# A change to a kernel

A Trainium2 kernel in raw Bass. Each change is traced through the code before it is run; then its result is given, and at the end why.

## The inputs

From the reference program:

~~~python
kernel_name = 'mk_lm_tower_d2_tok_ids512_r4_d45d56'
~~~

The reference program's inputs, by name, type and shape:

~~~text
x: int32 [16, 128]
L0_tok_E: float32 [30522, 128]
L0_tok_Wq: float32 [128, 16]
L0_tok_bq: float32 [16]
L0_tok_Wk: float32 [128, 16]
L0_tok_bk: float32 [16]
L0_tok_Wv: float32 [128, 16]
L0_tok_bv: float32 [16]
L0_tok_Wo: float32 [128, 128]
L0_tok_bo: float32 [128]
L0_tok_ln_g: float32 [128]
L0_tok_ln_b: float32 [128]
L0_tok_W1: float32 [128, 512]
L0_tok_b1: float32 [512]
L0_tok_W2: float32 [512, 128]
L0_tok_b2: float32 [128]
L0_attn_ip_w: float32 [128, 128]
L0_attn_ip_b: float32 [128]
L0_attn_fw_ln_g: float32 [2, 128]
L0_attn_fw_ln_b: float32 [2, 128]
L0_attn_fw_slow_w: float32 [2, 1544, 128]
L0_attn_fw_out_w: float32 [2, 128, 512]
L0_attn_ff_ln_g: float32 [128]
L0_attn_ff_ln_b: float32 [128]
L0_attn_ff_w1: float32 [512, 128]
L0_attn_ff_b1: float32 [512]
L0_attn_ff_w2: float32 [128, 512]
L0_attn_ff_b2: float32 [128]
L0_ffn_ln_in_g: float32 [128]
L0_ffn_ln_in_b: float32 [128]
L0_ffn_router_w: float32 [128, 16]
L0_ffn_router_b: float32 [16]
L0_ffn_ew1: float32 [16, 128, 512]
L0_ffn_eb1: float32 [16, 512]
L0_ffn_ew2: float32 [16, 512, 128]
L0_ffn_eb2: float32 [16, 128]
L0_ffn_sw1: float32 [128, 256]
L0_ffn_sb1: float32 [256]
L0_ffn_sw2: float32 [256, 128]
L0_ffn_sb2: float32 [128]
L0_ffn_ff_ln_g: float32 [128]
L0_ffn_ff_ln_b: float32 [128]
L0_ffn_ff_w1: float32 [128, 512]
L0_ffn_ff_b1: float32 [512]
L0_ffn_ff_w2: float32 [512, 128]
L0_ffn_ff_b2: float32 [128]
L1_attn_in_proj_w: float32 [3, 512, 128]
L1_attn_conv_w: float32 [3, 256, 4]
L1_attn_conv_b: float32 [3, 256]
L1_attn_x_proj_w: float32 [3, 64, 256]
L1_attn_dt_proj_w: float32 [3, 256, 32]
L1_attn_dt_proj_b: float32 [3, 256]
L1_attn_A_log: float32 [3, 256, 16]
L1_attn_D_param: float32 [3, 256]
L1_attn_out_proj_w: float32 [3, 128, 256]
L1_attn_ln_g: float32 [3, 128]
L1_attn_ln_b: float32 [3, 128]
L1_attn_lstm_w_ih: float32 [2, 256, 128]
L1_attn_lstm_w_hh: float32 [2, 256, 64]
L1_attn_lstm_b_ih: float32 [2, 256]
L1_attn_lstm_b_hh: float32 [2, 256]
L1_attn_fusion_w: float32 [128, 256]
L1_attn_fusion_b: float32 [128]
L1_ffn_gate_w: float32 [64, 128]
L1_ffn_w1: float32 [64, 128, 64]
L1_ffn_w3: float32 [64, 128, 64]
L1_ffn_w2: float32 [64, 64, 128]
L1_ffn_sw1: float32 [128, 128]
L1_ffn_sw3: float32 [128, 128]
L1_ffn_sw2: float32 [128, 128]
~~~

## The kernel

This version passes the check below. Parts that the changes do not touch are left out, as marked.

~~~python
import numpy as np
from contextlib import ExitStack
import concourse.bass as bass
from concourse import mybir
from concourse.bass import ds
FP32 = mybir.dt.float32
BF16 = mybir.dt.bfloat16
U32 = mybir.dt.uint32
ALU = mybir.AluOpType
ACT = mybir.ActivationFunctionType
AX = mybir.AxisListType
P = 128
BATCH = 16
D = 128
GROUPS = 4
GS = BATCH // GROUPS
GT = GS * P
# ... lines 18 to 20 left out
def open_semaphores(nc, names):
    return {n: nc.alloc_semaphore(n) for n in names.split()}
# ... lines 23 to 30 left out
        last = nc.vector.bn_stats(stats[:, j, :], psum[:, j, :])
# ... lines 32 to 35 left out
        last = nc.vector.bn_aggr(moments[:, j, :], stats[:, j, :])
# ... lines 37 to 39 left out
NORM_SEMS = "ln_stats ln_moments ln_var ln_rstd xh_done xT_mm xT_done "
# ... lines 41 to 73 left out
def token_stage(nc, io, m):
# ... lines 75 to 79 left out
    with ExitStack() as mem:
        def sb(name, shape, dt=FP32):
            return mem.enter_context(nc.sbuf_tensor(name, shape, dt))
# ... lines 83 to 118 left out
        ident = m.ident
        n_w = [0]
        with nc.Block() as block:
# ... lines 122 to 147 left out
            def _(act):
# ... lines 149 to 155 left out
                with act.Fori(0, LAYERS) as layer:
                    for g in range(GROUPS):
                        act.wait_ge(s["qk_mm"], layer * 4 + (g + 1))
                        nc.scalar.activation(qT[:, g, :], X[g][0:DH, :], ACT.Identity, bias=bqs[:, 0:1],
                                             scale=0.25).then_inc(s["q_done"], 1)
# ... lines 161 to 169 left out
                    for k in range(2):
                        dst = (h1T, hT)[k]
                        for g in range(GROUPS):
                            act.wait_ge(s["xT_mm"], layer * 8 + (4 * k + g + 1))
                            nc.scalar.activation(dst[:, g, :], X[g][:, :], ACT.Identity, bias=lngb[:, 1:2],
                                                 scale=lngb[:, 0:1]).then_inc((s["h1_ready"], s["ht_ready"])[k], 1)
# ... lines 176 to 292 left out
        def sb(name, shape, dt=FP32):
            return mem.enter_context(nc.sbuf_tensor(name, shape, dt))
# ... lines 295 to 330 left out
def ffn_stage(nc, io, m, tag, w, src, dst, func, extra=()):
# ... lines 332 to 335 left out
        def sb(name, shape, dt=FP32):
            return mem.enter_context(nc.sbuf_tensor(name, shape, dt))
# ... lines 338 to 399 left out
def delta_rule_stage(nc, io, m, w):
# ... lines 401 to 406 left out
    ITEMS = LAYERS * BATCH
# ... lines 408 to 415 left out
    with ExitStack() as mem:
        def sb(name, shape, dt=FP32):
            return mem.enter_context(nc.sbuf_tensor("fw_" + name, shape, dt))
# ... lines 419 to 451 left out
        TURNS = range(ITEMS + LAG)
# ... lines 453 to 460 left out
        with nc.Block() as block:
# ... lines 462 to 498 left out
            def _(pool):
# ... lines 500 to 502 left out
                for g in range(ITEMS // GROUP):
                    pool.wait_ge(s["blocks_in"], 16 * (g + 1))
                    z = Z[:, g % 2]
                    for u in range(1, BLK - 1):
                        rows = BLK - 1 - u
# ... lines 508 to 523 left out
            def _(act):
# ... lines 525 to 554 left out
                for t in TURNS:
# ... lines 556 to 579 left out
                    if feeds(e):
                        act.wait_ge(s["tf_mm"], e + 1)
                        nc.scalar.activation(xfT[:, :], tf_ps, ACT.Identity, bias=w["ffn_gb"][:, 1:2],
                                             scale=w["ffn_gb"][:, 0:1]).then_inc(s["tf_done"], 1)
# ... lines 584 to 604 left out
            def _(dve):
# ... lines 606 to 629 left out
                def normalise(j):
                    if j > 0:
                        dve.wait_ge(s["xT_mm"], j)
                    if j < BATCH:
                        dve.wait_ge(s["rstd_done"], 1 if j < GROUP else 2)
                        mean, scale = mom[:, j, 0:1], rstd[:, j:j + 1]
                    else:
                        dve.wait_ge(s["pair_rstd"], pairs_until(j - 2))
                        mean, scale = pair_mom[:, (j - 2) % ITEMS, 1, 0:1], pair_rstd[:, (j - 2) % ITEMS, 1:2]
# ... lines 639 to 649 left out
                for t in TURNS:
# ... lines 651 to 705 left out
                    if front(b):
                        dve.wait_ge(s["out_mm"], b + 1)
                        to = m.res if b < BATCH else m.h
# ... lines 709 to 714 left out
            def _(pe):
# ... lines 716 to 757 left out
                def right_side(j):
                    if j > 0:
                        pe.wait_ge(s["o_done"], j)
                    for h in range(H):
                        last = nc.tensor.matmul(RU8[:, h, :], XT[:, j % SLOTS, h, :], vb[:, j % LAG, h, :], start=(h == 0), stop=False,
                                                skip_group_check=True)
# ... lines 764 to 846 left out
def attention_stage(nc, io, m):
    with ExitStack() as mem:
        def sb(name, shape, dt=FP32):
            return mem.enter_context(nc.sbuf_tensor("aw_" + name, shape, dt))
# ... lines 851 to 869 left out
DIN, NSTATE, NTAPS, DTR = 256, 16, 4, 32
HALVES = DIN // P
def recurrent_input_stage(nc, io, m):
    s = open_semaphores(nc, NORM_SEMS)
    with ExitStack() as mem:
        def sb(name, shape, dt=FP32):
            return mem.enter_context(nc.sbuf_tensor(name, shape, dt))
# ... lines 877 to 893 left out
GATES, HD = 4, 64
CELL = 3
# ... lines 896 to 907 left out
def mamba_input_stage(nc, io, m, z, layer, src):
    s = open_semaphores(nc, "padded in_mm in_done taps conv_done u_done")
    with ExitStack() as mem:
        def sb(name, shape, dt=FP32):
            return mem.enter_context(nc.sbuf_tensor("mi%d_%s" % (layer, name), shape, dt))
# ... lines 913 to 966 left out
def mamba_step_size_stage(nc, io, m, z, layer):
    s = open_semaphores(nc, "dbl_mm dtin_done hi_done rest_done mid_done split_done dt_mm x_done abs_done exp_done ln_done "
                            "w_done d_done t_done dt_done a_exp dtu_done")
    with ExitStack() as mem:
        def sb(name, shape, dt=FP32):
            return mem.enter_context(nc.sbuf_tensor("ms%d_%s" % (layer, name), shape, dt))
        xw, dw, db = z["xw"], z["dw"], z["db"]
        dtin = sb("dtin", [DTR, GROUPS, GT])
        rest = sb("rest", [32, GROUPS, GT])
        e, w = z["y"], z["dtu"]
        ln = sb("ln", [P, HALVES, BATCH * P])
        with nc.Block() as block:
# ... lines 979 to 994 left out
            def _(act):
                act.wait_ge(m.front_loaded, FRONT_LOADS * (layer + 1))
                nc.scalar.activation(z["a"][:, :, :], z["a_log"][:, :, :], ACT.Exp).then_inc(s["a_exp"], 1)
                for g in range(GROUPS):
                    act.wait_ge(s["dbl_mm"], g + 1)
                    nc.scalar.activation(dtin[:, g, :], m.bank[g][0:DTR, :], ACT.Copy).then_inc(s["dtin_done"], 1)
# ... lines 1001 to 1005 left out
                for f in range(HALVES):
# ... lines 1007 to 1009 left out
                    nc.scalar.activation(e[:, f, :], e[:, f, :], ACT.Exp, scale=-1.0).then_inc(s["exp_done"], 1)
# ... lines 1011 to 1013 left out
            def _(dve):
# ... lines 1015 to 1017 left out
                for g in range(GROUPS):
                    dve.wait_ge(s["dbl_mm"], g + 1)
                    nc.vector.tensor_copy(z["bc"][32:64, g, :], m.bank[g][32:64, :]).then_inc(s["hi_done"], 1)
                    dve.wait_ge(s["hi_done"], g + 1)
                    nc.vector.tensor_tensor(rest[:, g, :], m.bank[g][32:64, :], z["bc"][32:64, g, :], ALU.subtract).then_inc(s["rest_done"], 1)
                    dve.wait_ge(s["rest_done"], g + 1)
                    nc.vector.tensor_copy(z["bc"][0:32, g, :], rest[:, g, :]).then_inc(s["mid_done"], 1)
                    dve.wait_ge(s["mid_done"], g + 1)
                    nc.vector.tensor_tensor(z["bc"][64:96, g, :], rest[:, g, :], z["bc"][0:32, g, :], ALU.subtract).then_inc(s["split_done"], 1)
                dve.wait_ge(s["split_done"], GROUPS)
                for f in range(HALVES):
                    dve.wait_ge(s["exp_done"], f + 1)
                    nc.vector.tensor_scalar(w[:, f, :], e[:, f, :], 1.0, -1.0, ALU.add, ALU.add).then_inc(s["w_done"], 1)
# ... lines 1031 to 1036 left out
                    nc.vector.tensor_tensor(w[:, f, :], ln[:, f, :], e[:, f, :], ALU.add).then_inc(s["t_done"], 1)
                    dve.wait_ge(s["t_done"], f + 1)
                    nc.vector.scalar_tensor_tensor(out=z["dt"][:, f, :], in0=z["dt"][:, f, :], scalar=0.0, in1=w[:, f, :], op0=ALU.max,
                                                   op1=ALU.add).then_inc(s["dt_done"], 1)
                dve.wait_ge(s["dt_done"], HALVES)
            @block.gpsimd
            def _(pool):
                for f in range(HALVES):
                    pool.wait_ge(s["dt_done"], f + 1)
                    nc.gpsimd.tensor_tensor(z["dtu"][:, f, :], z["dt"][:, f, :], z["u"][:, f, :], ALU.mult).then_inc(s["dtu_done"], 1)
                pool.wait_ge(s["dtu_done"], HALVES)
    close_semaphores(nc, s)
# ... lines 1049 to 1081 stand in the diff
                if layer < 2:
# ... lines 1083 to 1200 stand in the diff
        w, gb = z["wo"], z["gb"]
        n = norm_buffers(sb, "mo%d" % layer)
        bank4 = [k.rearrange("p (j c) -> p j c", j=GS) for k in m.bank]
        with nc.Block() as block:
            @block.gpsimd
            def _(pool):
                norm_pool(nc, pool, n, m, s, 0)
            @block.scalar
            def _(act):
                act.wait_ge(m.back_loaded, BACK_LOADS * (layer + 1))
                norm_scale(nc, act, lambda g: m.mT[:, g, :], lambda g: m.bank[2 * g], gb, s, 0)
# ... lines 1212 to 1227 stand in the diff
                            nc.tensor.matmul(bank4[2 * g + 1][:, j, :], z["y"][:, f, cols], w[:, f, :], start=(f == 0), stop=False)
                        last = nc.tensor.matmul(bank4[2 * g + 1][:, j, :], src[:, g, j * P:(j + 1) * P], m.ident, start=False, stop=True)
                    last.then_inc(s["out_mm"], 1)
                norm_transpose(nc, pe, lambda g: bank4[2 * g], n, m, s, 0)
    close_semaphores(nc, s)
def lstm_input_stage(nc, io, m, r):
    s = open_semaphores(nc, "w_in scaled bias_done g_mm g_done")
    with ExitStack() as mem:
        def sb(name, shape, dt=FP32):
            return mem.enter_context(nc.sbuf_tensor("ls_" + name, shape, dt))
        wih = sb("wih", [P, 2, GATES * HD])
        bias = sb("bias", [P, 2, GATES])
        bsum = sb("bsum", [P, GATES])
        pre, whh = r["pre"], r["whh"]
        with nc.Block() as block:
            @block.sync
            def _(sp):
                for dst, a in [(wih[:, :, :], io["lstm_w_ih"]), (whh[:, :, :], io["lstm_w_hh"]), (bias[:, :, :], io["lstm_bias"])]:
                    sp.dma_start(dst, a).then_inc(s["w_in"], 16)
            @block.gpsimd
            def _(pool):
                nc.gpsimd.memset(r["hs"][:, 0:1, :], 0.0)
                nc.gpsimd.memset(r["cell"][:, :], 0.0)
            @block.scalar
            def _(act):
                act.wait_ge(s["bias_done"], 2)
                for g in range(GROUPS):
                    for q in range(GATES):
                        act.wait_ge(s["g_mm"], GATES * g + q + 1)
                        bank = m.bank[q][:, :].rearrange("p (b t) -> p b t", b=GS)
                        for d in range(2):
                            rows = slice(HD * d, HD * (d + 1))
# ... lines 1260 to 1262 left out
                            last = nc.scalar.activation(dst, bank[rows], ACT.Identity, bias=bsum[rows, q:q + 1],
                                                        scale=1.0 if q == CELL else 0.5)
                        last.then_inc(s["g_done"], 1)
                act.wait_ge(s["g_done"], GATES * GROUPS)
            @block.vector
            def _(dve):
# ... lines 1269 to 1272 left out
                nc.vector.tensor_tensor(bsum[:, :], bias[:, 0, :], bias[:, 1, :], ALU.add).then_inc(s["bias_done"], 1)
# ... lines 1274 to 1279 left out
            def _(pe):
                pe.wait_ge(s["w_in"], 48)
                for g in range(GROUPS):
                    for q in range(GATES):
                        if g > 0:
                            pe.wait_ge(s["g_done"], GATES * (g - 1) + q + 1)
# ... lines 1286 to 1290 left out
def lstm_output_stage(nc, m, r):
    s = open_semaphores(nc, "out_done")
# ... lines 1293 to 1296 left out
            nc.vector.tensor_scalar(by_seq[0:HD], r["hs"][0:HD, 1:P + 1, :].rearrange("p t b -> p b t"), 0.5, None, ALU.mult)
            nc.vector.tensor_scalar(by_seq[HD:P, :, ::-1], r["hs"][HD:P, 1:P + 1, :].rearrange("p t b -> p b t"), 0.5, None,
                                    ALU.mult).then_inc(s["out_done"], 1)
            dve.wait_ge(s["out_done"], 1)
    close_semaphores(nc, s)
def fusion_stage(nc, io, m):
    s = open_semaphores(nc, "w_in out_mm added")
    with ExitStack() as mem:
# ... lines 1305 to 1307 left out
        with nc.Block() as block:
# ... lines 1309 to 1313 left out
            def _(dve):
                for g in range(GROUPS):
                    dve.wait_ge(s["out_mm"], g + 1)
                    seqs = slice(GS * g, GS * (g + 1))
                    nc.vector.tensor_tensor(m.h[:, seqs, :], m.h[:, seqs, :], bank4[g], ALU.add).then_inc(s["added"], 1)
                dve.wait_ge(s["added"], GROUPS)
            @block.tensor
            def _(pe):
                pe.wait_ge(s["w_in"], 32)
                for g in range(GROUPS):
                    for j in range(GS):
                        cols = slice(j * P, (j + 1) * P)
                        nc.tensor.matmul(bank4[g][:, j, :], m.ones_row[0:1, 0:P], b[:, :], start=True, stop=False)
                        nc.tensor.matmul(bank4[g][:, j, :], m.mT[:, g, cols], w[:, 0, :], start=False, stop=False)
                        last = nc.tensor.matmul(bank4[g][:, j, :], m.lstmT[:, g * GT + j * P:g * GT + (j + 1) * P], w[:, 1, :],
                                                start=False, stop=True)
                    last.then_inc(s["out_mm"], 1)
    close_semaphores(nc, s)
def recurrent_stage(nc, io, m):
    with ExitStack() as mem:
        def sb(name, shape, dt=FP32):
            return mem.enter_context(nc.sbuf_tensor(name, shape, dt))
        m.xT = sb("xT", [P, GROUPS, GT])
        m.mT = m.xT
# ... lines 1338 to 1345 stand in the diff
                return inner.enter_context(nc.sbuf_tensor(name, shape, dt))
            m.select = sbi("select", [96, 2 * NSTATE, P], BF16)
            z = dict(u=sbi("u", [P, HALVES, BATCH * P]), gate=sbi("gate", [P, HALVES, BATCH * P]),
                                dt=sbi("dt", [P, HALVES, BATCH * P]), dtu=sbi("dtu", [P, HALVES, BATCH * P]),
                                y=sbi("y", [P, HALVES, BATCH * P]), a=sbi("a", [P, HALVES, NSTATE]),
                                bc=sbi("bc", [96, GROUPS, GT], BF16), w=sbi("mw", [P, 2 * DIN]), cw=sbi("mcw", [P, HALVES, NTAPS]),
                     cb=sbi("mcb", [P, HALVES]), xw=sbi("mxw", [P, HALVES, DTR + 2 * NSTATE]), dw=sbi("mdw", [DTR, DIN]),
                     db=sbi("mdb", [P, HALVES]), a_log=sbi("ma_log", [P, HALVES, NSTATE]), dparam=sbi("mdparam", [P, HALVES]),
                     wo=sbi("mwo", [P, HALVES, D]), gb=sbi("mgb", [P, 2]))
            selector_stage(nc, io, m, z)
            for layer in range(3):
                src = m.xT if layer == 0 else m.mT
                mamba_input_stage(nc, io, m, z, layer, src)
                mamba_step_size_stage(nc, io, m, z, layer)
                mamba_scan_stage(nc, io, m, z, r, layer)
                mamba_output_stage(nc, io, m, z, layer, src)
        lstm_output_stage(nc, m, r)
        fusion_stage(nc, io, m)
def selector_stage(nc, io, m, z):
    s = open_semaphores(nc, "w_in made")
    with nc.sbuf_tensor("which", [96, 2 * NSTATE], FP32) as which:
        with nc.Block() as block:
# ... lines 1368 to 1372 left out
            def _(dve):
                dve.wait_ge(s["w_in"], 16)
                nc.vector.tensor_copy(m.select[:, :, :], which[:, :].unsqueeze(2).to_broadcast([96, 2 * NSTATE, P])).then_inc(s["made"], 1)
                dve.wait_ge(s["made"], 1)
    close_semaphores(nc, s)
SLOT_TILE = 256
# ... lines 1379 to 1384 left out
        before=sb(tag + "_before", [P, n + 1, experts]), place=sb(tag + "_place", [P, n, experts]),
        product=sb(tag + "_product", [P, n, experts]), pos=sb(tag + "_pos", [P, 2, n]),
        iota=sb(tag + "_iota", [P, experts]), earlier=sb(tag + "_earlier", [P, P]), ones=sb(tag + "_ones", [P, P]))
def choose_two(nc, dve, r, s):
    n, E = BATCH, r["E"]
    for b in range(n):
        last = nc.vector.max(out=r["top"][:, b, :], in_=r["scores"][:, b, :])
# ... lines 1392 to 1394 left out
        last = nc.vector.max_index(r["index"][:, b, :], r["top"][:, b, :], r["scores"][:, b, :])
# ... lines 1396 to 1400 left out
        last = nc.vector.tensor_tensor(r["chosen"][k][:, :, :], r["iota"][:, :].unsqueeze(1).to_broadcast([P, n, E]),
                                       r["indexf"][:, k, :].unsqueeze(2).to_broadcast([P, n, E]), ALU.is_equal)
# ... lines 1403 to 1405 left out
    nc.vector.tensor_tensor(r["both"][:, :, :], r["chosen"][0][:, :, :], r["chosen"][1][:, :, :], ALU.add).then_inc(s["both_done"], 1)
    dve.wait_ge(s["both_done"], 1)
    for b in range(n):
        dve.wait_ge(s["before_done"], b + 1)
        nc.vector.tensor_tensor(r["before"][:, b + 1, :], r["before"][:, b, :], r["both"][:, b, :], ALU.add).then_inc(s["before_done"], 1)
# ... lines 1411 to 1413 left out
        nc.tensor.matmul(dst[:, b, :], r["earlier"][:, :], r["both"][:, b, :], start=True, stop=False, skip_group_check=True)
        last = nc.tensor.matmul(dst[:, b, :], r["ones"][:, :], r["before"][:, b, :], start=False, stop=True, skip_group_check=True)
    last.then_inc(s["count_mm"], 1)
def pick(nc, dve, r, table, s, base):
    for k in range(2):
# ... lines 1419 to 1422 left out
        nc.vector.tensor_reduce(out=r["pos"][:, k, :], in_=r["product"][:, :, :], axis=AX.X, op=ALU.add).then_inc(s["picked"], 1)
# ... lines 1424 to 1431 left out
def combine_stage(nc, io, m, tag, buffer, slots, weights, dst, gathered):
    s = open_semaphores(nc, "first_done second_done")
# ... lines 1434 to 1459 left out
def mixture1_norm_stage(nc, io, m, x):
    s = open_semaphores(nc, NORM_SEMS + "w_in")
    with ExitStack() as mem:
        def sb(name, shape, dt=FP32):
            return mem.enter_context(nc.sbuf_tensor(name, shape, dt))
# ... lines 1465 to 1498 left out
def mixture1_route_stage(nc, io, m, x):
    s = open_semaphores(nc, ROUTE_SEMS + "w_in logit_mm max_done shift_done exp_done sum_done rz_done gate_done tiles_mm tiles_done ends_done "
                            "base_done place_done slot_done te_done weights_done comb_done combT_mm combT_done bias_mm bias_done up_mm up_done down_mm down_done")
    with ExitStack() as mem:
        def sb(name, shape, dt=FP32):
            return mem.enter_context(nc.sbuf_tensor(name, shape, dt))
# ... lines 1505 to 1516 left out
        tiles, ends, base = sb("r1_tiles", [P, E1]), sb("r1_ends", [P, E1]), sb("r1_base", [P, E1])
# ... lines 1518 to 1530 left out
        with nc.Block() as block:
# ... lines 1532 to 1568 left out
                nc.vector.tensor_copy(x["weights"][:, :, :], r["top"][:, :, 0:2].rearrange("p n k -> p k n")).then_inc(s["weights_done"], 1)
# ... lines 1570 to 1612 left out
            def _(pe):
                pe.wait_ge(s["w_in"], 176)
                for t in range(BATCH):
                    nc.tensor.matmul(small[:, t, :], m.ones_row[0:1, 0:P], b[:, :], start=True, stop=False, skip_group_check=True)
                    last = nc.tensor.matmul(small[:, t, :], x["hT"][:, t // GS, t % GS * P:(t % GS + 1) * P], w[:, :], start=False, stop=True,
                                            skip_group_check=True)
# ... lines 1619 to 1647 left out
def mixture1_expert_stage(nc, io, m, x):
# ... lines 1649 to 1654 left out
    with ExitStack() as mem:
        def sb(name, shape, dt=FP32):
            return mem.enter_context(nc.sbuf_tensor(name, shape, dt))
# ... lines 1658 to 1669 left out
        with nc.Block() as block:
# ... lines 1671 to 1704 left out
            def _(dve):
                def turn(t, k):
                    dve.wait_ge(s["xT_mm"], t + 1)
                    nc.vector.tensor_scalar(xT[:, k, :].rearrange("p (j c) -> p j c", j=HT), xT_ps[k % 2], x["gb"][:, 0:1], x["gb"][:, 1:2],
                                            ALU.mult, ALU.add).then_inc(s["xT_done"], 1)
# ... lines 1710 to 1726 left out
            def _(pe):
                pe.sem_inc(s["up_done"], FC)
                def turn(t, i, k):
                    pe.wait_ge(loaded[k], i * (16 * LOADS) + 16 * LOADS)
                    for j in range(HT):
                        last = nc.tensor.transpose(xT_ps[k % 2][:, j, :], xs[:, k, j, :], m.ident)
                    last.then_inc(s["xT_mm"], 1)
# ... lines 1734 to 1762 left out
def mixture1_stage(nc, io, m):
    with ExitStack() as mem:
        def sb(name, shape, dt=FP32):
            return mem.enter_context(nc.sbuf_tensor(name, shape, dt))
# ... lines 1767 to 1777 left out
def mixture2_route_stage(nc, io, m, x):
    s = open_semaphores(nc, NORM_SEMS + ROUTE_SEMS + "w_in logit_mm scores_done sum_done eps_done rz_done norm_done over_done capped_done "
                            "valid_done slot_base slot_done shift_done weight_done up_mm silu_done gated_done down_mm down_done")
    with ExitStack() as mem:
        def sb(name, shape, dt=FP32):
            return mem.enter_context(nc.sbuf_tensor(name, shape, dt))
# ... lines 1784 to 1792 left out
        act1, gated = sb("r2_act1", [P, 2, GT]), sb("r2_gated", [P, 2, GT])
# ... lines 1794 to 1842 left out
                nc.vector.tensor_tensor(x["weights"][:, :, :], top[:, :, :], valid[:, :, :], ALU.mult).then_inc(s["weight_done"], 1)
# ... lines 1844 to 1888 left out
def mixture2_expert_stage(nc, io, m, x):
# ... lines 1890 to 1894 left out
    with ExitStack() as mem:
        def sb(name, shape, dt=FP32):
            return mem.enter_context(nc.sbuf_tensor(name, shape, dt))
# ... lines 1898 to 1901 left out
        gated = sb("e2_gated", [H2, 2, SLOT_TILE])
# ... lines 1903 to 1908 left out
        with nc.Block() as block:
# ... lines 1910 to 1937 left out
            def _(dve):
                def turn(e, k):
                    dve.wait_ge(s["xT_mm"], e + 1)
                    nc.vector.tensor_copy(xT[:, k, :].rearrange("p (j c) -> p j c", j=HT), xT_ps[k % 2]).then_inc(s["xT_done"], 1)
                def gate(e, k):
# ... lines 1943 to 1965 left out
            def _(pe):
                def turn(i, k):
                    pe.wait_ge(loaded[k], i * (16 * LOADS) + 16 * LOADS)
                    for j in range(HT):
                        last = nc.tensor.transpose(xT_ps[k % 2][:, j, :], xs[:, k, j, :], m.ident)
                    last.then_inc(s["xT_mm"], 1)
# ... lines 1972 to 1997 left out
def mixture2_stage(nc, io, m):
    with ExitStack() as mem:
        def sb(name, shape, dt=FP32):
            return mem.enter_context(nc.sbuf_tensor(name, shape, dt))
        x = dict(xh=sb("x2h", [P, BATCH, D]), slots=sb("slots2", [P, 2, BATCH], U32), targets=sb("targets2", [P, 2, BATCH], U32),
                            weights=sb("weights2", [P, 2, BATCH]))
# ... lines 2004 to 2025 left out
def setup_stage(nc, io, m):
    s = open_semaphores(nc, "zero_done const_done")
# ... lines 2028 to 2039 left out
def store_stage(nc, io, m):
    s = open_semaphores(nc, "stored")
# ... lines 2042 to 2047 left out
def program(nc, io):
    with ExitStack() as mem:
        m = Model()
        m.psum = mem.enter_context(nc.psum_tensor("psum", [P, 8, 512], FP32))
        m.bank = [m.psum[:, i, :] for i in range(8)]
        m.ident_t = mem.enter_context(nc.sbuf_tensor("ident", [P, P], FP32))
        m.ident = m.ident_t[:, :]
# ... lines 2055 to 2058 left out
        m.zeros = mem.enter_context(nc.sbuf_tensor("zeros", [P, 16 * D], FP32))
# ... lines 2060 to 2071 left out
def rows(a):
    a = np.asarray(a)
    return a.reshape(-1, P, a.shape[-1]).transpose(1, 0, 2)
def layouts(i):
# ... lines 2076 to 2087 left out
    o["L0_tok_bv"] = np.broadcast_to(i["L0_tok_bv"], (P, 16))
# ... lines 2089 to 2092 left out
    o["L0_tok_W1"] = rows(i["L0_tok_W1"].T)
    o["L0_tok_W2"] = rows(i["L0_tok_W2"])
# ... lines 2095 to 2102 left out
    o["L0_attn_ff_w2"] = rows(i["L0_attn_ff_w2"].T)
    o["L0_attn_fw_ln_g"] = i["L0_attn_fw_ln_g"][:, :, None]
    o["L0_attn_fw_ln_b"] = i["L0_attn_fw_ln_b"][:, :, None]
    slow = i["L0_attn_fw_slow_w"].reshape(2, 8, 193, D)
    o["fw_qkv"] = np.stack([slow[:, :, 64 * n:64 * n + 64].reshape(2, 512, D) for n in range(3)], 1).transpose(0, 3, 1, 2)
    o["fw_beta"] = slow[:, :, 192].transpose(0, 2, 1)
    o["fw_out"] = i["L0_attn_fw_out_w"].transpose(0, 2, 1).reshape(2, 4, P, D).transpose(0, 2, 1, 3)
    o["fw_causal"] = np.triu(np.ones((P, P), np.float32))
    for n in ("in_proj_w", "x_proj_w", "dt_proj_w", "out_proj_w"):
        o["L1_attn_" + n] = i["L1_attn_" + n].transpose(0, 2, 1)
    o["L1_attn_x_proj_w"] = o["L1_attn_x_proj_w"].reshape(3, 2, P, 64).transpose(0, 2, 1, 3)
# ... lines 2114 to 2119 stand in the diff
        o["L1_attn_" + n] = i["L1_attn_" + n][:, :, None]
    gate_order = [3, 0, 1, 2]
    o["lstm_w_ih"] = i["L1_attn_lstm_w_ih"].reshape(2, 4, 64, D)[:, gate_order].reshape(2, 256, D).transpose(2, 0, 1)
    whh = np.zeros((P, 4, P), np.float32)
    for d in range(2):
        whh[64 * d:64 * d + 64, :, 64 * d:64 * d + 64] = i["L1_attn_lstm_w_hh"][d].reshape(4, 64, 64)[gate_order].transpose(2, 0, 1)
    o["lstm_w_hh"] = whh
    o["lstm_bias"] = np.stack([i["L1_attn_lstm_b_ih"], i["L1_attn_lstm_b_hh"]]).reshape(2, 2, 4, 64)[:, :, gate_order].transpose(1, 3, 0, 2).reshape(P, 2, 4)
    o["L1_attn_fusion_w"] = rows(i["L1_attn_fusion_w"].T)
    o["L1_attn_fusion_b"] = i["L1_attn_fusion_b"].reshape(1, D)
    for n in ("ln_in_g", "ln_in_b", "sb1", "ff_ln_g", "ff_ln_b", "ff_b1"):
# ... lines 2131 to 2135 left out
    for n in ("sw2", "ff_w2"):
        o["L0_ffn_" + n] = rows(i["L0_ffn_" + n])
# ... lines 2138 to 2140 left out
    w132 = np.zeros((E2, P, 2 * H2 + D), np.float32)
# ... lines 2142 to 2145 left out
    o["iota"] = np.broadcast_to(np.arange(64, dtype=np.float32), (P, 64))
    o["earlier"] = (np.arange(P)[:, None] < np.arange(P)[None, :]).astype(np.float32)
    o["selector"] = (np.arange(96)[:, None] % 32 == np.arange(32)[None, :]).astype(np.float32)
# ... lines 2149 to 2166 left out
~~~

## The check

Each version is built for the chip and then run in the instruction-level simulator with its race detector on. The run must end, and the outputs must be finite and agree with the reference within bounds. A version can fail by a data race, a semaphore race, a deadlock, NaN or inf, wrong values, a read of memory that it has not written, or a refusal by the build. The simulator fills memory that was never written with NaN and refuses most reads of bytes that still belong to an earlier tile.

## Change 1, to the kernel above

~~~diff
--- before.py
+++ after.py
@@ -1049,33 +1049,35 @@
 def mamba_scan_stage(nc, io, m, z, r, layer):
     lstm = layer < 2
     first_step = layer * STEPS
-    CHUNKS = 2
-    CS = BATCH // CHUNKS
-    CT = CS * P
-    TURNS = CHUNKS * HALVES * NSTATE
-    s = open_semaphores(nc, "b_mm c_mm c_copied decay_done dbu_done scan_done hc_done y_mm y_done "
-                            "step_mm gates_done part_f_done part_i_done cell_done tanh_done hidden_done")
+    CHUNKS = GROUPS
+    TURNS = CHUNKS * NSTATE
+    SPLIT = GT - (256 if lstm else 192)
+    QUARTER = 32
+    s = open_semaphores(nc, "diag_done b_mm c_mm c_copied b_copied decay_done dbu_done rest_done scan_done hc_done du_mm y_mm y_done "
+                            "step_mm gates_done parts_done cell_mm cell_kept tanh_done hidden_done")
     with ExitStack() as mem:
         def sb(name, shape, dt=FP32):
             return mem.enter_context(nc.sbuf_tensor("mc%d_%s" % (layer, name), shape, dt))
-        dparam = z["dparam"]
-        dbu = sb("dbu", [P, 2, CT])
-        states = sb("states", [P, 2, CT])
-        hc = sb("hc", [P, 2, CT])
-        c_sb = sb("c_sb", [P, 2, CT])
-        b_ps = m.psum[:, 0:2, :].rearrange("p a b -> p (a b)")
-        c_ps, step_bank = m.bank[2], m.bank[3]
-        decay_ps = m.psum[:, 4:6, :].rearrange("p a b -> p (a b)")
-        decay4 = decay_ps.rearrange("p (b t) -> p b t", b=CS)
-        y_ps = m.psum[:, 6:8, :].rearrange("p a b -> p (a b)")
+        dbu = sb("dbu", [P, 2, HALVES, GT])
+        states = sb("states", [P, 2, HALVES, GT])
+        hc = sb("hc", [P, 2, HALVES, GT])
+        c_sb = sb("c_sb", [P, 2, GT])
+        b_sb = sb("b_sb", [P, 2, GT - SPLIT])
+        eye, diag = sb("eye", [P, QUARTER]), sb("diag", [P, HALVES, QUARTER])
+        half_ident = sb("half_ident", [P, P])
+        b_ps, c_ps, step_bank = m.bank[0], m.bank[1], m.bank[2]
+        decay_ps = m.psum[:, 4:6, :]
+        decay4 = decay_ps.rearrange("p f (b t) -> p f b t", b=GS)
+        y_ps = m.psum[:, 6:8, :]
         step_ps = step_bank[:, 0:GATES * BATCH]
-        gates_ps = step_bank[:, 64:64 + 3 * BATCH]
-        part_f_ps = step_bank[:, 128:128 + BATCH]
-        dt4 = z["dt"][:, :, :].rearrange("p f (b t) -> p f b t", b=BATCH)
-        bc = z["bc"][:, :, :].rearrange("p g t -> p (g t)")
-        hs, cell, fresh, part_i, tanh_cell = r["hs"], r["cell"][:, :], r["fresh"][:, :], r["part_i"][:, :], r["tanh_cell"][:, :]
+        fresh_cell_ps = step_bank[:, 64:64 + 2 * BATCH]
+        fresh_ps, cell_ps = fresh_cell_ps[:, 0:BATCH], fresh_cell_ps[:, BATCH:]
+        tanh_ps = step_bank[:, 96:96 + BATCH]
+        bc = z["bc"]
+        hs, gates, parts = r["hs"], r["gates"], r["parts"]
         def turn(k):
-            return k // (HALVES * NSTATE), k // NSTATE % HALVES, k % NSTATE
+            c = k // NSTATE
+            return c, slice(c * GT, (c + 1) * GT), k % NSTATE
         with nc.Block() as block:
             @block.sync
             def _(sp):
@@ -1083,118 +1085,164 @@
                     load_front(sp, io, m, z, layer + 1)
             @block.gpsimd
             def _(pool):
+                def rest(k):
+                    c, cols, n = turn(k)
+                    pool.wait_ge(s["b_copied"], k + 1)
+                    if k >= 2:
+                        pool.wait_ge(s["scan_done"], 2 * (k - 2) + 2)
+                    nc.gpsimd.tensor_tensor(dbu[:, k % 2, :, SPLIT:GT], z["dtu"][:, :, c * GT + SPLIT:(c + 1) * GT],
+                                            b_sb[:, k % 2, :].unsqueeze(1).to_broadcast([P, HALVES, GT - SPLIT]), ALU.mult).then_inc(s["rest_done"], 1)
+                rest(0)
                 for k in range(TURNS):
-                    pool.wait_ge(s["scan_done"], k + 1)
-                    pool.wait_ge(s["c_copied"], 2 * k + 2)
+                    pool.wait_ge(s["scan_done"], 2 * k + 2)
+                    pool.wait_ge(s["c_copied"], k + 1)
                     if k >= 2:
                         pool.wait_ge(s["y_mm"], k - 1)
-                    nc.gpsimd.tensor_tensor(hc[:, k % 2, :], states[:, k % 2, :], c_sb[:, k % 2, :], ALU.mult).then_inc(s["hc_done"], 1)
+                    nc.gpsimd.tensor_tensor(hc[:, k % 2], states[:, k % 2], c_sb[:, k % 2, :].unsqueeze(1).to_broadcast([P, HALVES, GT]),
+                                            ALU.mult).then_inc(s["hc_done"], 1)
+                    if k + 1 < TURNS:
+                        rest(k + 1)
             @block.scalar
             def _(act):
-                nc.scalar.activation(decay4[:, :, 0:1], dt4[:, 0, 0:CS, 0:1], ACT.Copy, scale=0.0)
+                def decay(k, f):
+                    c, cols, n = turn(k)
+                    if k >= 1:
+                        act.wait_ge(s["scan_done"], 2 * (k - 1) + f + 1)
+                    nc.scalar.activation(decay4[:, f, :, 1:P], z["dt"][:, f, cols].rearrange("p (b t) -> p b t", b=GS)[:, :, 1:P], ACT.Exp,
+                                         scale=z["a"][:, f, n:n + 1]).then_inc(s["decay_done"], 1)
+                def copy_b(k):
+                    act.wait_ge(s["b_mm"], k + 1)
+                    if k >= 2:
+                        act.wait_ge(s["rest_done"], k - 1)
+                    nc.scalar.activation(b_sb[:, k % 2, :], b_ps[:, SPLIT:GT], ACT.Copy).then_inc(s["b_copied"], 1)
+                nc.scalar.activation(decay4[:, :, :, 0:1].rearrange("p f b o -> p (f b) o"),
+                                     z["dt"][:, 0, 0:HALVES * GS].unsqueeze(2), ACT.Copy, scale=0.0)
+                if lstm:
+                    nc.scalar.activation(cell_ps, r["cell"][:, :], ACT.Copy)
+                copy_b(0)
                 for k in range(TURNS):
-                    c, f, n = turn(k)
+                    decay(k, 0)
                     if lstm:
                         act.wait_ge(s["step_mm"], k + 1)
-                        nc.scalar.activation(gates_ps, step_ps[:, 0:3 * BATCH], ACT.Tanh)
-                        nc.scalar.activation(fresh, step_ps[:, CELL * BATCH:(CELL + 1) * BATCH], ACT.Tanh).then_inc(s["gates_done"], 1)
-                    if k >= 1:
-                        act.wait_ge(s["scan_done"], k)
-                    nc.scalar.activation(decay4[:, :, 1:P], dt4[:, f, c * CS:(c + 1) * CS, 1:P], ACT.Exp,
-                                         scale=z["a"][:, f, n:n + 1]).then_inc(s["decay_done"], 1)
-                    if lstm:
-                        act.wait_ge(s["cell_done"], k + 1)
-                        nc.scalar.activation(tanh_cell, cell, ACT.Tanh, scale=0.5).then_inc(s["tanh_done"], 1)
+                        nc.scalar.activation(gates[:, :], step_ps[:, 0:3 * BATCH], ACT.Tanh)
+                        nc.scalar.activation(fresh_ps, step_ps[:, CELL * BATCH:(CELL + 1) * BATCH], ACT.Tanh).then_inc(s["gates_done"], 1)
+                    decay(k, 1)
+                    act.wait_ge(s["c_mm"], k + 1)
                     if k >= 2:
                         act.wait_ge(s["hc_done"], k - 1)
-                    for j in range(2):
-                        act.wait_ge(s["c_mm"], 2 * k + j + 1)
-                        nc.scalar.activation(c_sb[:, k % 2, j * 512:(j + 1) * 512], c_ps, ACT.Copy).then_inc(s["c_copied"], 1)
+                    nc.scalar.activation(c_sb[:, k % 2, :], c_ps, ACT.Copy).then_inc(s["c_copied"], 1)
+                    if lstm:
+                        act.wait_ge(s["cell_mm"], k + 1)
+                        nc.scalar.activation(tanh_ps, cell_ps, ACT.Tanh, scale=0.5).then_inc(s["tanh_done"], 1)
+                    if k + 1 < TURNS:
+                        copy_b(k + 1)
+                if lstm:
+                    nc.scalar.activation(r["cell"][:, :], cell_ps, ACT.Copy).then_inc(s["cell_kept"], 1)
+                    act.wait_ge(s["cell_kept"], 1)
             @block.vector
             def _(dve):
                 dve.wait_ge(m.back_loaded, BACK_LOADS * (layer + 1))
-                def finish(q):
-                    c, f = q // HALVES, q % HALVES
-                    dve.wait_ge(s["y_mm"], NSTATE * (q + 1))
-                    nc.vector.scalar_tensor_tensor(out=z["y"][:, f, c * CT:(c + 1) * CT], in0=z["u"][:, f, c * CT:(c + 1) * CT],
-                                                   scalar=dparam[:, f:f + 1], in1=y_ps, op0=ALU.mult, op1=ALU.add).then_inc(s["y_done"], 1)
+                for i in range(P // QUARTER):
+                    rows = slice(QUARTER * i, QUARTER * (i + 1))
+                    nc.vector.tensor_copy(eye[rows, :], m.ident[rows, rows])
+                nc.vector.tensor_scalar(half_ident[:, :], m.ident, 0.5, None, ALU.mult).then_inc(s["diag_done"], 1)
+                dve.wait_ge(s["diag_done"], 1)
+                for f in range(HALVES):
+                    last = nc.vector.tensor_scalar(diag[:, f, :], eye[:, :], z["dparam"][:, f:f + 1], None, ALU.mult)
+                last.then_inc(s["diag_done"], 1)
+                def finish(c):
+                    dve.wait_ge(s["y_mm"], NSTATE * (c + 1))
+                    cols = slice(c * GT, (c + 1) * GT)
+                    nc.vector.tensor_tensor(z["y"][:, :, cols], y_ps, z["gate"][:, :, cols], ALU.mult).then_inc(s["y_done"], 1)
                 for k in range(TURNS):
-                    c, f, n = turn(k)
+                    c, cols, n = turn(k)
+                    dve.wait_ge(s["b_mm"], k + 1)
+                    nc.vector.tensor_tensor(dbu[:, k % 2, :, 0:SPLIT], b_ps[:, 0:SPLIT].unsqueeze(1).to_broadcast([P, HALVES, SPLIT]),
+                                            z["dtu"][:, :, c * GT:c * GT + SPLIT], ALU.mult).then_inc(s["dbu_done"], 1)
+                    if n == 2 and c > 0:
+                        finish(c - 1)
                     if lstm:
                         dve.wait_ge(s["gates_done"], k + 1)
-                        nc.vector.scalar_tensor_tensor(out=part_f_ps, in0=gates_ps[:, 2 * BATCH:3 * BATCH], scalar=1.0, in1=cell, op0=ALU.add,
-                                                       op1=ALU.mult).then_inc(s["part_f_done"], 1)
-                        nc.vector.scalar_tensor_tensor(out=part_i, in0=gates_ps[:, BATCH:2 * BATCH], scalar=1.0, in1=fresh, op0=ALU.add,
-                                                       op1=ALU.mult).then_inc(s["part_i_done"], 1)
-                        dve.wait_ge(s["part_f_done"], k + 1)
-                        dve.wait_ge(s["part_i_done"], k + 1)
-                        nc.vector.scalar_tensor_tensor(out=cell, in0=part_f_ps, scalar=0.5, in1=part_i, op0=ALU.mult,
-                                                       op1=ALU.add).then_inc(s["cell_done"], 1)
-                    dve.wait_ge(s["b_mm"], k + 1)
-                    if k >= 2:
-                        dve.wait_ge(s["scan_done"], k - 1)
-                    nc.vector.tensor_tensor(dbu[:, k % 2, :], b_ps, z["dtu"][:, f, c * CT:(c + 1) * CT], ALU.mult).then_inc(s["dbu_done"], 1)
-                    if n == 1 and k > NSTATE:
-                        finish(k // NSTATE - 1)
-                    if lstm:
-                        dve.wait_ge(s["tanh_done"], k + 1)
-                        nc.vector.scalar_tensor_tensor(out=hs[:, first_step + k + 1, :], in0=gates_ps[:, 0:BATCH], scalar=1.0,
-                                                       in1=tanh_cell, op0=ALU.add, op1=ALU.mult).then_inc(s["hidden_done"], 1)
-                    dve.wait_ge(s["decay_done"], k + 1)
+                        nc.vector.scalar_tensor_tensor(out=parts[:, :], in0=gates[:, BATCH:3 * BATCH], scalar=1.0, in1=fresh_cell_ps, op0=ALU.add,
+                                                       op1=ALU.mult).then_inc(s["parts_done"], 1)
+                    dve.wait_ge(s["dbu_done"], k + 1)
+                    dve.wait_ge(s["rest_done"], k + 1)
                     if k >= 2:
                         dve.wait_ge(s["hc_done"], k - 1)
-                    dve.wait_ge(s["dbu_done"], k + 1)
-                    nc.vector.tensor_tensor_scan(out=states[:, k % 2, :], data0=decay_ps,
-                                                 data1=dbu[:, k % 2, :], initial=0.0, op0=ALU.mult, op1=ALU.add).then_inc(s["scan_done"], 1)
-                finish(CHUNKS * HALVES - 1)
-                dve.wait_ge(s["y_done"], CHUNKS * HALVES)
+                    for f in range(HALVES):
+                        dve.wait_ge(s["decay_done"], 2 * k + f + 1)
+                        nc.vector.tensor_tensor_scan(out=states[:, k % 2, f, :], data0=decay_ps[:, f, :], data1=dbu[:, k % 2, f, :], initial=0.0,
+                                                     op0=ALU.mult, op1=ALU.add).then_inc(s["scan_done"], 1)
+                        if lstm and f == 0:
+                            dve.wait_ge(s["tanh_done"], k + 1)
+                            nc.vector.scalar_tensor_tensor(out=hs[:, first_step + k + 1, :], in0=gates[:, 0:BATCH], scalar=1.0, in1=tanh_ps,
+                                                           op0=ALU.add, op1=ALU.mult).then_inc(s["hidden_done"], 1)
+                finish(CHUNKS - 1)
+                dve.wait_ge(s["y_done"], CHUNKS)
             @block.tensor
             def _(pe):
                 def broadcast_b(k):
-                    c, f, n = turn(k)
+                    c, cols, n = turn(k)
                     if k >= 1:
                         pe.wait_ge(s["dbu_done"], k)
-                    for j in range(2):
-                        last = nc.tensor.matmul(b_ps[:, j * 512:(j + 1) * 512], m.select[:, n, :], bc[0:96, c * CT + j * 512:c * CT + (j + 1) * 512],
-                                                start=True, stop=True)
-                    last.then_inc(s["b_mm"], 1)
-                def broadcast_c(k, j):
-                    c, f, n = turn(k)
-                    if 2 * k + j >= 1:
-                        pe.wait_ge(s["c_copied"], 2 * k + j)
-                    nc.tensor.matmul(c_ps, m.select[:, n + NSTATE, :], bc[0:96, c * CT + j * 512:c * CT + (j + 1) * 512],
-                                     start=True, stop=True).then_inc(s["c_mm"], 1)
+                        pe.wait_ge(s["b_copied"], k)
+                    nc.tensor.matmul(b_ps, m.select[:, n, :], bc[0:96, c, :], start=True, stop=True).then_inc(s["b_mm"], 1)
+                def broadcast_c(k):
+                    c, cols, n = turn(k)
+                    if k >= 1:
+                        pe.wait_ge(s["c_copied"], k)
+                    nc.tensor.matmul(c_ps, m.select[:, n + NSTATE, :], bc[0:96, c, :], start=True, stop=True).then_inc(s["c_mm"], 1)
+                def tiles(weights, src, start, stop):
+                    for f in range(HALVES):
+                        for i in range(P // QUARTER):
+                            rows = slice(QUARTER * i, QUARTER * (i + 1))
+                            to = QUARTER * ((i + f) % (P // QUARTER))
+                            last = nc.tensor.matmul(y_ps[to:to + QUARTER, f, :], weights(f)[rows, :], src(f)[rows, :], start=start, stop=stop,
+                                                    skip_group_check=True)
+                    return last
+                def skip_path(c):
+                    if c > 0:
+                        pe.wait_ge(s["y_done"], c)
+                    else:
+                        pe.wait_ge(s["diag_done"], 2)
+                    tiles(lambda f: diag[:, f, :], lambda f: z["u"][:, f, c * GT:(c + 1) * GT], True, False).then_inc(s["du_mm"], 1)
                 def accumulate(k):
-                    c, f, n = turn(k)
+                    c, cols, n = turn(k)
+                    if n == 0:
+                        skip_path(c)
                     pe.wait_ge(s["hc_done"], k + 1)
-                    if n == 0 and k > 0:
-                        pe.wait_ge(s["y_done"], k // NSTATE)
-                    for j in range(2):
-                        last = nc.tensor.matmul(y_ps[:, j * 512:(j + 1) * 512], m.ident, hc[:, k % 2, j * 512:(j + 1) * 512],
-                                                start=(n == 0), stop=(n == NSTATE - 1), skip_group_check=True)
-                    last.then_inc(s["y_mm"], 1)
+                    tiles(lambda f: eye[:, :], lambda f: hc[:, k % 2, f, :], False, n == NSTATE - 1).then_inc(s["y_mm"], 1)
                 def lstm_step(k):
                     if k >= 1:
                         pe.wait_ge(s["hidden_done"], k)
                     nc.tensor.matmul(step_ps, m.ident, r["pre"][:, first_step + k, :, :].rearrange("p q b -> p (q b)"),
                                      start=True, stop=False, skip_group_check=True)
                     for q in range(GATES):
-                        last = nc.tensor.matmul(step_ps[:, q * BATCH:(q + 1) * BATCH], r["whh"][:, q, :], hs[:, first_step + k, :],
-                                                start=False, stop=(q == GATES - 1), skip_group_check=True)
+                        for d in range(2):
+                            rows = slice(HD * d, HD * (d + 1))
+                            last = nc.tensor.matmul(step_ps[rows, q * BATCH:(q + 1) * BATCH], r["whh"][rows, q, rows], hs[rows, first_step + k, :],
+                                                    start=False, stop=(q == GATES - 1), skip_group_check=True)
                     last.then_inc(s["step_mm"], 1)
+                def lstm_cell(k):
+                    pe.wait_ge(s["parts_done"], k + 1)
+                    nc.tensor.matmul(cell_ps, half_ident[:, :], parts[:, BATCH:2 * BATCH], start=True, stop=False, skip_group_check=True)
+                    nc.tensor.matmul(cell_ps, m.ident, parts[:, 0:BATCH], start=False, stop=True, skip_group_check=True).then_inc(s["cell_mm"], 1)
+                broadcast_b(0)
                 for k in range(TURNS):
                     if lstm:
                         lstm_step(k)
-                    broadcast_b(k)
-                    broadcast_c(k, 0)
+                    broadcast_c(k)
                     if k >= 2:
                         accumulate(k - 2)
-                    broadcast_c(k, 1)
+                    if lstm:
+                        lstm_cell(k)
+                    if k + 1 < TURNS:
+                        broadcast_b(k + 1)
                 accumulate(TURNS - 2)
                 accumulate(TURNS - 1)
     close_semaphores(nc, s)
 def mamba_output_stage(nc, io, m, z, layer, src):
-    s = open_semaphores(nc, NORM_SEMS + "gated out_mm")
+    s = open_semaphores(nc, NORM_SEMS + "out_mm")
     with ExitStack() as mem:
         def sb(name, shape, dt=FP32):
             return mem.enter_context(nc.sbuf_tensor("mo%d_%s" % (layer, name), shape, dt))
@@ -1212,16 +1260,12 @@
                 act.wait_ge(s["xT_done"], GROUPS)
             @block.vector
             def _(dve):
-                for g in range(GROUPS):
-                    cols = slice(g * GT, (g + 1) * GT)
-                    nc.vector.tensor_tensor(z["y"][:, :, cols], z["y"][:, :, cols], z["gate"][:, :, cols], ALU.mult).then_inc(s["gated"], 1)
                 dve.wait_ge(s["out_mm"], GROUPS)
                 norm_vector(nc, dve, lambda g: bank4[2 * g + 1], n, s, 0)
             @block.tensor
             def _(pe):
                 pe.wait_ge(m.back_loaded, BACK_LOADS * (layer + 1))
                 for g in range(GROUPS):
-                    pe.wait_ge(s["gated"], g + 1)
                     for j in range(GS):
                         cols = slice(g * GT + j * P, g * GT + (j + 1) * P)
                         for f in range(HALVES):
@@ -1338,8 +1382,7 @@
         m.lstmT = m.zeros
         recurrent_input_stage(nc, io, m)
         r = dict(pre=sb("ls_pre", [P, P, GATES, BATCH]), hs=sb("ls_hs", [P, P + 1, BATCH]), whh=sb("ls_whh", [P, GATES, P]),
-                 fresh=sb("ls_fresh", [P, BATCH]), cell=sb("ls_cell", [P, BATCH]), tanh_cell=sb("ls_tanh", [P, BATCH]),
-                 part_i=sb("ls_part_i", [P, BATCH]))
+                 cell=sb("ls_cell", [P, BATCH]), gates=sb("ls_gates", [P, 3 * BATCH]), parts=sb("ls_parts", [P, 2 * BATCH]))
         lstm_input_stage(nc, io, m, r)
         with ExitStack() as inner:
             def sbi(name, shape, dt=FP32):
@@ -2114,6 +2157,9 @@
     o["L1_attn_out_proj_w"] = o["L1_attn_out_proj_w"].reshape(3, 2, P, D).transpose(0, 2, 1, 3)
     o["L1_attn_conv_w"] = i["L1_attn_conv_w"].reshape(3, 2, P, 4).transpose(0, 2, 1, 3)
     o["L1_attn_A_log"] = i["L1_attn_A_log"].reshape(3, 2, P, 16).transpose(0, 2, 1, 3)
+    on = (np.arange(P) - 32) % P
+    o["L1_attn_in_proj_w"] = np.concatenate([o["L1_attn_in_proj_w"][:, :, :3 * P], o["L1_attn_in_proj_w"][:, :, 3 * P + on]], 2)
+    o["L1_attn_out_proj_w"] = np.stack([o["L1_attn_out_proj_w"][:, :, 0], o["L1_attn_out_proj_w"][:, on, 1]], 2)
     for n in ("conv_b", "dt_proj_b", "D_param"):
         o["L1_attn_" + n] = i["L1_attn_" + n].reshape(3, 2, P).transpose(0, 2, 1)
     for n in ("ln_g", "ln_b"):
~~~

### Trace

**1. The hunks.**
- Scan head: `CHUNKS` = 4, `TURNS` = 64, `SPLIT` = 256 (lstm) or 320. New SBUF: `b_sb`, `eye`, `diag`, `half_ident`; `dbu`, `states`, `hc` become [P,2,2,512]. PSUM: `b_ps` bank 0, `c_ps` bank 1, `step_bank` bank 2 (`step_ps` columns 0:64, `fresh_ps` 64:80, `cell_ps` 80:96, `tanh_ps` 96:112), `decay_ps` banks 4–5, `y_ps` banks 6–7, one bank per `f`.
- Scan body: GpSimd `rest`; ScalarE `decay`, `copy_b`, cell copies; VectorE builds `eye`, `diag`, `half_ident`; TensorE `tiles`, `skip_path`, split `whh` matmuls, `lstm_cell`.
- Output stage: the gating and `gated` are removed.
- `r`: `gates` and `parts` replace `fresh`, `tanh_cell`, `part_i`.
- `layouts`: the second gate half and second `out_proj` half are rotated by 32.

**2. Counts.** The old `TURNS` was 2·2·16 = 64 and the new is 4·16 = 64, so the `hs` and `pre` indices are unchanged. `scan_done` and `decay_done` get two increments a turn; pool waits 2k+2, that is 2 at k=0 and 128 at k=63, both reached. `y_mm` ends at 64, `finish(3)` waits 64. `y_done` ends at 4.

**3. Can the waits form a cycle?** Turn 0: PE `broadcast_b(0)`, `lstm_step(0)`, `broadcast_c(0)` wait on nothing. ACT runs `copy_b(0)`, `decay(0,0)`, gates, `decay(0,1)`, the `c_sb` copy. Pool `rest(0)` follows `b_copied` 1. DVE runs `dbu`, `parts`, scan f=0; PE `lstm_cell(0)`, ACT tanh, DVE `hs`, scan f=1. Then `broadcast_b(1)` has `dbu_done` 1 and `b_copied` 1. At the chunk edge, `finish(0)` sits in DVE turn 18 and needs `y_mm` 16, given by `accumulate(15)` in PE turn 17. `skip_path(1)` runs in PE turn 18 and waits `y_done` 1; `finish(0)` needs only `b_mm` 19 before it, issued at the end of PE turn 17. No cycle.

**4. Bank 0.** `b_ps` had one reader; it now has two on different engines:
- ACT `copy_b(k)`: waits `b_mm` k+1 and `rest_done` k−1, reads `b_ps[:, SPLIT:GT]`.
- DVE turn k: `dve.wait_ge(s["b_mm"], k + 1)`, reads `b_ps[:, 0:SPLIT]`.

At k=0 both are released by the same increment, `b_mm` = 1. DVE first waits on `b_copied` indirectly through `rest_done`, which stands after its own read. ACT has no wait on `dbu_done`. Both cover 128 partitions of bank 0, columns 0:256 against 256:512. Is a read beside a read harmful? The Trainium skill, PSUM — Partial Sum Buffer, states that two engines on one bank and quadrant raise `PSUM_COLLISION`, ScalarE read with VectorE read included and on disjoint columns too. So this pair is unordered on every turn, 0 to 63, in all three layers. Whether the race detector reports two reads the Trainium skill does not say. The PE overwrite is closed by `dbu_done` k and `b_copied` k.

**5. `cell_ps`, first write.** `nc.scalar.activation(cell_ps, r["cell"][:, :], ACT.Copy)` carries no increment and writes bank 2, columns 80:96. PE `lstm_step(0)` has no wait at k=0 and writes `step_ps` in bank 2 with `start=True`. Nothing orders the two: ACT's copy has no wait before it, and PE's only earlier instruction is `broadcast_b(0)`, also free of waits. This is a ScalarE write beside a TensorE write in one bank, all four quadrants, at layer 0. In the old code ACT first touched the step bank only after `step_mm`. The DVE reader of these bytes, `parts`, follows `gates_done` 1, a later ACT instruction, so that read is covered by queue order at best.

**6. `cell_ps`, last read.** The final `nc.scalar.activation(r["cell"], cell_ps, ACT.Copy)` follows ACT's `cell_mm` 64 wait, so the PE write is ordered. DVE's `hs` at k=63 reads `tanh_ps` in bank 2 after `tanh_done` 64, the very instruction before the copy. ACT read and DVE read of bank 2 then start together: a second collision pair, late in the stage.

**7. Bank 2 in steady state.** The chain is `step_mm` → gates, `fresh_ps` → `gates_done` → `parts` → `parts_done` → `lstm_cell` → `cell_mm` → `tanh_ps` → `tanh_done` → `hs` → `hidden_done` → next step. Each link is a wait. `start=True` clears bits only, so `cell_ps` data survives `lstm_step`; `lstm_cell` overwrites it and then adds. `parts` = (i+1)·fresh | (f+1)·cell, and cell = 0.5·part_f + part_i, the old formula. `parts` and `hs` take one PSUM input each.

**8. Removed wait on `dbu`.** The old `scan_done` k−1 wait is gone from DVE. At k=2, `dbu` waits `b_mm` 3; `broadcast_b(2)` waited `b_copied` 2; `copy_b(1)` follows ACT turn 0, which has seen no `scan_done`. With lstm, PE passed `hidden_done` 1 in turn 1, and `parts_done` 2 was incremented by a DVE instruction later than both scans of turn 0. In layer 2, PE has only `dbu_done` 2, also later than them on the same queue. The hazard is a same-engine write after read, behind a completed later instruction; closed by that chain.

**9. Row tiles.** In `tiles`, f=0 sends row tile i to quadrant i of bank 6, f=1 to quadrant (i+1)%4 of bank 7. Four row tiles share a bank on different quadrants. The Trainium skill, TensorE: Matmul & The Clock Gate, ties the tile position to the start partitions 0/32/64/96, which hold. The PSUM page quotes the vendor that different row tiles may not use one bank at once, while the measured error is per bank and quadrant. In `lstm_step` the full-array identity matmul is followed by 64×64 tiles on the same quadrants, with no wait, but these differ in tiling mode, and the measured error is for row tiles of one tiling mode. The row tiles of `tiles` are possible conflicts, not shown certain. Each `skip_path` matmul with `start=True` clears only its own quadrant, so the accumulation bits are sound.

**10. Rotation.** For f=1, output partition p holds channel (p−32)%128. `on[p]` = (p−32)%128 selects the same channel for gate columns 384+`on` and for `out_proj[:, on, 1]`. `u`, `dparam` and `hc` stay unrotated on the input side. Consistent.

**11. Other new operands.** `eye` copies are followed by `half_ident`'s increment and a DVE wait; PE waits `diag_done` 2 in `accumulate(0)` at turn 2, but `lstm_cell(0)` uses `half_ident` at turn 0, covered by `parts_done` 1, incremented after DVE's wait on `diag_done` 1. The zero column of `decay4` is [P,8,1] on both sides. GpSimd touches SBUF only. SBUF grows by about 1 KiB for the small tiles and `b_sb` adds 2 KiB while `c_sb` loses 4 KiB. `finish` overwrites `z["y"]` columns that PE does not read in this stage. The removed `gated` wait is replaced by `y_done` 4 and the block end.

**12. Weighing.** Values, counts and liveness hold. Two accesses are unordered on the printed lines at turn 0 of layer 0: the ACT write of `cell_ps` against `lstm_step(0)` in bank 2 (step 5), and the ACT and DVE reads of bank 0 (step 4), which recur each turn. In both the bytes are disjoint, so the version passes if the detector judges by address alone; the rule of the chip is by bank and quadrant. The forecast is a PSUM bank conflict, first at the start of the layer 0 scan.

Verdict before the run: it fails with a data race (chance of passing: 36 in 100).

### Result

The version failed with a data race.

~~~text
PsumBankConflict: PSUM bank conflict (core 0): Activation WRITE(psum) and the earlier PE WRITE(psum) both use PSUM bank 2, partitions 0-31, and nothing orders them: the earlier instruction is PE instruction #4277 and engine Activation is only synchronized with PE instructions through #4275.
Prior Instruction I-14220 :  PE Matmult out=[dt.float32@psum_set+1024:[[4096, 128], [1, 64]]] in=[dt.float32@ls_pre_set:[[8192, 128], [1, 64]], dt.float32@ident_set:[[128, 128], [1, 128]]] start_tensor_calc=True stop_tensor_calc=False tile_size=(128, 128) tile_position=(0, 0) 
Current Instruction I-12410 : ACT Activation out=[dt.float32@psum_set+1104:[[4096, 128], [1, 16]]] in=[dt.float32@ls_cell_set:[[16, 128], [1, 16]], 0, 1, 0] func=ActivationFunctionType.Copy 
~~~

## Trying a fix

Step 5 found this: the ACT write at psum_set+1104 is the first `cell_ps` copy, and PE #4277 is the identity matmul of `lstm_step(0)`. PE must wait for that copy. The read pairs of steps 4 and 6 need ordering too.

~~~diff
--- before.py
+++ after.py
@@ -1119,5 +1119,5 @@
                                      z["dt"][:, 0, 0:HALVES * GS].unsqueeze(2), ACT.Copy, scale=0.0)
                 if lstm:
-                    nc.scalar.activation(cell_ps, r["cell"][:, :], ACT.Copy)
+                    nc.scalar.activation(cell_ps, r["cell"][:, :], ACT.Copy).then_inc(s["cell_kept"], 1)
                 copy_b(0)
                 for k in range(TURNS):
@@ -1138,6 +1138,7 @@
                         copy_b(k + 1)
                 if lstm:
+                    act.wait_ge(s["hidden_done"], TURNS)
                     nc.scalar.activation(r["cell"][:, :], cell_ps, ACT.Copy).then_inc(s["cell_kept"], 1)
-                    act.wait_ge(s["cell_kept"], 1)
+                    act.wait_ge(s["cell_kept"], 2)
             @block.vector
             def _(dve):
@@ -1158,4 +1159,5 @@
                     c, cols, n = turn(k)
                     dve.wait_ge(s["b_mm"], k + 1)
+                    dve.wait_ge(s["b_copied"], k + 1)
                     nc.vector.tensor_tensor(dbu[:, k % 2, :, 0:SPLIT], b_ps[:, 0:SPLIT].unsqueeze(1).to_broadcast([P, HALVES, SPLIT]),
                                             z["dtu"][:, :, c * GT:c * GT + SPLIT], ALU.mult).then_inc(s["dbu_done"], 1)
@@ -1216,4 +1218,6 @@
                     if k >= 1:
                         pe.wait_ge(s["hidden_done"], k)
+                    else:
+                        pe.wait_ge(s["cell_kept"], 1)
                     nc.tensor.matmul(step_ps, m.ident, r["pre"][:, first_step + k, :, :].rearrange("p q b -> p (q b)"),
                                      start=True, stop=False, skip_group_check=True)
~~~

The first copy now precedes `lstm_step(0)`, and `start=True` leaves its data. `cell_kept` ends at 2. ACT's `copy_b(k)` needs nothing from DVE turn k, so the new `b_copied` wait closes no cycle; `hidden_done` reaches 64 without the final copy. Bank 0 and bank 2 reads become ordered. What remains is how the check treats row tiles in `tiles` and `lstm_step`, and any value error that the first fault hid. Chance of passing: 80 in 100.

The patched version passed the check.

The run confirms the patched version under the check; it was not run on a chip. The patch cures the fault: the increment rides on the copy that `lstm_step(0)` waits for. The `b_copied` wait gives up the overlap of the two bank 0 reads, which the rule of the chip forbids, and keeps the split of `dbu`. The `b_copied` and `hidden_done` waits were not tested alone, so the run does not prove them needed.

## Why change 1 failed

The deciding rule is the one on the PSUM page that step 4 names: two engines are kept apart by bank and 32-partition quadrant, whatever the addresses. The passing kernel had no such copy, since `cell` stayed in SBUF, and ScalarE entered the step bank after `step_mm`. On a chip, that page reports `PSUM_COLLISION` when the two overlap and a ScalarE write mostly dropped, which could lose the initial cell state.

The trace in hindsight. Step 5 decided it, naming both instructions, bank 2 and columns 80:96. The doubt of step 12 is settled for two writes: the check judges by bank and quadrant, not by address.

Steps 4 and 11 give figures that hold only for layers 0 and 1: in layer 2 the columns are 0:320 against 320:512, and `b_sb` takes 1.5 KiB a partition, not 2 KiB. The patched version keeps `tiles` and the split `whh` matmuls unchanged, so the check does not report the possible conflicts of step 9. The pass does not show that a chip is free of them.

The patched version orders both read pairs: VectorE reads bank 0 after `b_copied` (step 4), and the last copy waits for `hidden_done` at `TURNS` (step 6). Whether the check reports read against read was not run. Step 11 assumed that the block end orders stages, and step 10 rests on the left-out column order of the gate.

To carry over. When a change seeds or saves state in a PSUM bank outside the loop, check the first and last trips. A wait under `if k >= 1` drops out on the first, and nothing in the loop follows the last. The prologue write and the epilogue read must be ordered, by a wait or a chain of waits, against every access by another engine to that bank and quadrant that could overlap them, even on disjoint columns.
